# A change to a kernel

A Trainium2 kernel in raw Bass. Each change is traced through the code before it is run; then its result is given, and at the end why.

## The inputs

From the reference program:

~~~python
kernel_name = 'mk_gnn_resnorm_d1_gnn_r32_d9e19a'
~~~

The reference program's inputs, by name, type and shape:

~~~text
x: float32 [3125, 128]
src: int32 [50000]
dst: int32 [50000]
L0_gnn_q1_w: float32 [128, 256]
L0_gnn_q1_b: float32 [256]
L0_gnn_k1_w: float32 [128, 256]
L0_gnn_k1_b: float32 [256]
L0_gnn_v1_w: float32 [128, 256]
L0_gnn_v1_b: float32 [256]
L0_gnn_s1_w: float32 [128, 128]
L0_gnn_s1_b: float32 [128]
L0_gnn_q2_w: float32 [128, 256]
L0_gnn_q2_b: float32 [256]
L0_gnn_k2_w: float32 [128, 256]
L0_gnn_k2_b: float32 [256]
L0_gnn_v2_w: float32 [128, 256]
L0_gnn_v2_b: float32 [256]
L0_gnn_s2_w: float32 [128, 128]
L0_gnn_s2_b: float32 [128]
L0_gnn_lin1_w: float32 [128, 128]
L0_gnn_lin1_b: float32 [128]
L0_gnn_lin2_w: float32 [128, 128]
L0_gnn_lin2_b: float32 [128]
~~~

## The kernel

This version passes the check below. Parts that the changes do not touch are left out, as marked.

~~~python
import concourse.bass as bass
import numpy as np
from concourse import mybir
from concourse.alu_op_type import AluOpType as ALU
from contextlib import ExitStack
P = 128
NODES, EDGES, F, HEADS = 3125, 50000, 128, 2
CHUNKS = -(-EDGES // P)
BINS = -(-NODES // P)
SLOTS = BINS * P
PAD_NODE = SLOTS - 1
FULL = EDGES // P
TAIL = EDGES - FULL * P
CT = -(-CHUNKS // P)
SIZES = (26, 38) + 6 * (48,) + (40, 24)
STARTS = tuple(int(n) for n in np.cumsum((0,) + SIZES))
NBLK, BLK, STEPS = len(SIZES), max(SIZES), STARTS[-1]
RING = 98
UN = 4
BC = 8
GQ = 8
S_SLOTS = 9
DVE_EVERY = 8
TAIL_SLOTS = 24
NB = 3
G = 4
BR = G * HEADS + 2
ENDS = 65
MASK_TILE = 10
PE_AHEAD = 1
T_AHEAD = 2
NGR = -(-BINS // G)
C1 = F + 1
CW = HEADS * C1
ROW_SETS = -(-NBLK // G)
BIG = 1e30
EPS_LN = 1e-5
FAR = -1e4
BLOCK_OF = tuple(j for j in range(NBLK) for _ in range(SIZES[j]))
assert CHUNKS + BINS - 1 <= STEPS and STEPS % BC == 0
def group(g):
    k = min(G, BINS - g * G)
    return g * G, k, k * P
def program(nc, A, out):
    f32, i32, bf16 = mybir.dt.float32, mybir.dt.int32, mybir.dt.bfloat16
    ACT = mybir.ActivationFunctionType
    AX = mybir.AxisListType.X
    x_d, src_d, dst_d = A["x"], A["src"], A["dst"]
    h_d = nc.dram_tensor("h_rows", (SLOTS, F), f32, kind="Internal").ap()
    dl_d = nc.dram_tensor("local_dst_rows", (STEPS, P), bf16, kind="Internal").ap()
    ctx = ExitStack()
    with ctx:
        def sb(name, shape, dt=f32):
            return ctx.enter_context(nc.sbuf_tensor(name, shape, dt))
        def sem(name):
            return ctx.enter_context(nc.semaphore(name))
# ... lines 57 to 59 left out
        table = sb("table", [P, BINS, 3, CW], bf16)
        acc = sb("acc", [P, BINS, CW])
        def lender(whole):
            used = [0]
            def lend(shape, dt=f32):
                n = int(np.prod(shape))
                w = n // 2 if dt == bf16 else n
                v = whole[:, used[0]:used[0] + w]
                used[0] += w
                v = v if dt == f32 else v.bitcast(dt)
                if len(shape) == 2:
                    v = v.rearrange("p (a b) -> p a b", a=shape[0])
                if len(shape) == 3:
                    v = v.rearrange("p (a b c) -> p a b c", a=shape[0], b=shape[1])
                return v
# ... lines 75 to 80 left out
        before = tmp([CT, STEPS])
        sel = tmp([CT, STEPS])
        step_f = tmp([STEPS])
        step128 = tmp([STEPS])
# ... lines 85 to 95 left out
        dl_r = tmp([NBLK, P])[0:BLK]
        dl_rb = tmp([NBLK, P], bf16)[0:BLK]
        same = tmp([NBLK, P], bf16)[0:BLK]
        firsts = tmp([STEPS])[0:2]
        lasts = tmp([STEPS])[0:2]
        single = tmp([STEPS])[0:2]
        joined = tmp([STEPS])[0:2]
# ... lines 103 to 123 left out
        ndl_e = sb("ndl_e", [P, STEPS])
        bin_i = sb("bin_i", [1, STEPS], i32)
        link = sb("link", [2, STEPS + 1])
        linkneg = sb("linkneg", [2, STEPS + 1])
        carry_f = sb("carry_f", [2, STEPS])
        carry_b = sb("carry_b", [2, STEPS])
        seg_f = sb("seg_f", [BLK, NBLK, P], bf16)
        seg_b = sb("seg_b", [BLK, NBLK, P], bf16)
        in_last = sb("in_last", [BLK, NBLK, P], bf16)
        in_first = sb("in_first", [BLK, NBLK, P], bf16)
        first_hot = sb("first_hot", [P, NBLK])
        ident = sb("ident", [P, P])
        ones = sb("ones", [2, P])
# ... lines 137 to 139 left out
        part_f = sb("part_f", [P, 1])
# ... lines 141 to 173 left out
        ps = ctx.enter_context(nc.psum_tensor("ps", [P, 8, 512], f32))
        bank_t = [ps[:, i, :] for i in (0, 1, 2)]
        bank_u = [ps[:, i, :] for i in (3, 4, 5)]
        bank_s, bank_r = ps[:, 6, :], ps[:, 7, :]
# ... lines 178 to 182 left out
        SEMS = """pads_set consts_set edges_in x_in weights_in dve_step ident_ready sel_ready prep_mm
# ... lines 184 to 189 left out
        S = {n: sem(n) for n in SEMS}
# ... lines 191 to 194 left out
        banks = [bank_s, bank_r]
        block = ctx.enter_context(nc.Block())
        N_EDGE_DMA = 6 + CT
        N_WEIGHT_DMA = 2 * (5 + 2 + G + 2)
        PREP = 3 + ROW_SETS
        NAMES = [("q1", "q2"), ("k1", "k2"), ("v1", "v2"), ("s1", "s2"), ("lin1", "lin2")]
        AHEAD = {"ACT": 2, "DVE": 3}
        SCAN_LINKS = 9
        def chain(eng, s, base=0):
            n = [0]
            def link_(ins):
                n[0] += 1
                ins.then_inc(s, 1)
                eng.wait_ge(s, base + n[0])
            link_.n = n
            return link_
        def rev(t):
            return t[:, ::-1]
        def bins_of(etype, step):
            _, v = nc.values_load_multi_w_load_instructions(
                bin_i[0:1, step:step + UN], engines=[etype], min_val=0, max_val=BINS - 1,
                skip_runtime_bounds_check_because="a step's bin is step - chunk, within 0..24 by the staircase")
            return v
        def slots():
            t = c = 0
            while c < STEPS:
                j = next((j for j in range(NBLK) if 0 <= t - STARTS[j + 1] < S_SLOTS), None)
                k = max((j for j in range(NBLK) if STARTS[j + 1] + S_SLOTS <= t), default=None)
                n = 0
                if k is not None:
                    since, width = t - STARTS[k + 1] - S_SLOTS + 1, (SIZES + (TAIL_SLOTS,))[k + 1]
                    n = min(STARTS[k] + SIZES[k] * since // width, STARTS[k + 1]) - c
                yield (t if t < STEPS else None), ((j, t - STARTS[j + 1]) if j is not None else None), range(c, c + n)
                t, c = t + 1, c + n
        by_dve = [False] * STEPS
        for a, _, cs in slots():
            for c in cs:
                by_dve[c] = a is None or c % DVE_EVERY == 1
        def made(l, c, dve):
            return l * by_dve.count(dve) + by_dve[:c + 1].count(dve)
        @block.sync
        def _(sp):
# ... lines 237 to 241 left out
                sp.dma_start(t[0:FULL - three, CT - 1, :],
                             d[three * P:FULL * P].rearrange("(p e) -> p e", e=P)).then_inc(S["edges_in"], 16)
                sp.dma_start(t[FULL - three:FULL - three + 1, CT - 1, 0:TAIL],
                             d[FULL * P:EDGES].rearrange("(p e) -> p e", p=1)).then_inc(S["edges_in"], 16)
            with nc.allow_non_contiguous_dma(reason="one value of each chunk"):
                lastcol = dst_d[0:FULL * P].rearrange("(c e) -> c e", e=P)[:, P - 1:P]
                sp.dma_start(prev_i[1:P, 0:1], lastcol[0:P - 1, :]).then_inc(S["edges_in"], 16)
                for t in range(1, CT):
                    n = min(P, CHUNKS - t * P)
                    sp.dma_start(prev_i[0:n, t:t + 1],
                                 lastcol[t * P - 1:t * P - 1 + n, :]).then_inc(S["edges_in"], 16)
            sp.dma_start(x_rows[:, 0:BINS - 1, :],
                         x_d[0:(BINS - 1) * P, :].rearrange("(t p) f -> p t f", p=P)).then_inc(S["x_in"], 16)
            sp.dma_start(x_rows[0:NODES - (BINS - 1) * P, BINS - 1, :],
                         x_d[(BINS - 1) * P:NODES, :]).then_inc(S["x_in"], 16)
            for w in range(ROW_SETS):
                sp.wait_ge(S["rb_ready"], w + 1)
                for j in range(G * w, min(G * (w + 1), NBLK)):
                    sp.dma_start(dl_d[STARTS[j]:STARTS[j + 1], :], dl_rb[0:SIZES[j], j, :]).then_inc(rows_out[w], 16)
            dl_flat = dl_d.rearrange("(o s) e -> o (s e)", o=1)
            per_layer = STEPS // BC
            for l in range(2):
                for q in range(per_layer):
                    n = l * per_layer + q
                    if n >= 2:
                        sp.wait_ge(S["hot_t_ready"], (n - 1) * (BC // UN))
                    w = BLOCK_OF[(q + 1) * BC - 1] // G
                    if l == 0 and (q == 0 or w != BLOCK_OF[q * BC - 1] // G):
                        sp.wait_ge(rows_out[w], 16 * len(range(G * w, min(G * (w + 1), NBLK))))
                    sp.dma_start(dl_bc[:, n % 2, :],
                                 dl_flat[:, q * BC * P:(q + 1) * BC * P].to_broadcast([P, BC * P])
                                 ).then_inc(dl_in[n % 2], 16)
                if l == 0:
                    for g in range(NGR):
                        t0, k, _ = group(g)
                        sp.wait_ge(S["rows_read"], g + 1)
                        sp.dma_start(h_d.rearrange("(t p) f -> p t f", p=P)[:, t0:t0 + k, :],
                                     h_out[g % 2][:, 0:k, :]).then_inc(h_saved[g % 2], 16)
            for g in range(NGR):
                t0, k, _ = group(g)
# ... lines 282 to 285 left out
                else:
                    assert k == 1
                    sp.dma_start(out[t0 * P:NODES, :], x_rows[0:NODES - t0 * P, t0, :]).then_inc(S["y_out"], 16)
            sp.wait_ge(S["y_out"], 16 * NGR)
        @block.gpsimd
        def _(pool):
# ... lines 292 to 298 left out
            nc.gpsimd.memset(ends[:, :, :], 0.0)
            def iota(t, step, n, base_step):
                return nc.gpsimd.iota(t, [[step, n]], base=0, channel_multiplier=base_step,
                                      allow_small_or_imprecise_dtypes=True)
# ... lines 303 to 307 left out
            iota(col_f[:, :], 1, P, 0)
            iota(part_f[:, :], 0, 1, 1).then_inc(S["consts_set"], 1)
            nc.gpsimd.memset(gathered[:, :, F:C1], 1.0).then_inc(S["ones_set"], 1)
            pool.wait_ge(S["prep_copied"], 1)
            for l, rows in enumerate((x_d, h_d)):
                if l == 1:
# ... lines 314 to 327 left out
        def _(act):
# ... lines 329 to 332 left out
            with nc.allow_non_contiguous_dma(reason="biases as columns"):
                for l in range(2):
                    def bias(n):
                        return A[f"L0_gnn_{NAMES[n][l]}_b"]
                    for n, t in enumerate((bq, bk)):
                        act.dma_start(t[:, l, :], bias(n).rearrange("(h k) -> k h", h=HEADS)).then_inc(S["weights_in"], 16)
# ... lines 339 to 341 left out
                    for n in (3, 4):
                        act.dma_start(bias_rows[BR - 5 + n:BR - 4 + n, l, :].rearrange("o (t k) -> o t k", t=G),
                                      bias(n).rearrange("(o a k) -> o a k", o=1, a=1).to_broadcast([1, G, F])
                                      ).then_inc(S["weights_in"], 16)
            for m in range(4):
                act.wait_ge(S["weights_tp"], m + 1)
                nc.scalar.copy(wqT[:, m, :], bank_t[m % 2][:, 0:F])
                nc.scalar.copy(wkT[:, m, 0:F], bank_t[m % 2][:, F:2 * F]).then_inc(S["weights_tp_copied"], 1)
            def row_set(w):
                act.wait_ge(S["prep_copied"], w + 3)
                nc.scalar.copy(dl_rb[:, G * w:min(G * (w + 1), NBLK), :],
                               dl_r[:, G * w:min(G * (w + 1), NBLK), :]).then_inc(S["rb_ready"], 1)
            row_set(0)
            for m in range(4):
                l, h = divmod(m, 2)
                act.wait_ge(S["qk_mm"], m + 1)
                nc.scalar.mul(qk[:, l, h * C1:(h + 1) * C1], bank_u[m % 2][:, 0:C1], F ** -0.5)
                nc.scalar.mul(qk_bias[:, l, h * C1:(h + 1) * C1], bank_u[m % 2][:, 256:256 + C1],
                              F ** -0.5).then_inc(S["qk_ready"], 1)
            for g in range(NGR):
                t0, k, w = group(g)
                act.wait_ge(S["x_tp"], g + 1)
                nc.scalar.copy(xT[:, t0 * P:t0 * P + w], bank_x[g % 2][:, 0:w]).then_inc(S["xT_ready"], 1)
            for w in range(1, ROW_SETS):
                row_set(w)
            def split(l, k):
                n = l * BINS + k
                if k < BINS:
                    if l == 0 and k == MASK_TILE:
                        act.wait_ge(S["masks_ready"], 1)
                        for w in range(ROW_SETS):
                            act.wait_ge(rows_out[w], 16 * len(range(G * w, min(G * (w + 1), NBLK))))
                    if l == 1 and k == MASK_TILE:
                        for i in range(2):
                            act.wait_ge(h_saved[i], 16 * len(range(i, NGR, 2)))
                    act.wait_ge(S["t_mm"], n + 1)
                    nc.scalar.copy(table[:, k, 0, :], bank_u[n % NB][:, 0:CW]).then_inc(S["part1"], 1)
                if k >= 1:
                    act.wait_ge(S["left_ready"], n)
                    nc.scalar.copy(table[:, k - 1, 1, :], left[:, (n - 1) % 2, :]).then_inc(S["part2"], 1)
            def scan(l, j, piece):
                s, r = l * NBLK + j, SIZES[j]
                if piece == 0:
                    act.wait_ge(S["row_tp"], s + 1)
# ... lines 386 to 395 left out
            def far_apart(l, c):
                if l * STEPS + c >= UN:
                    act.wait_ge(S["whot_ready"], l * STEPS + c - UN + 1)
                nc.scalar.activation(apart[:, c % UN, :], col_b[:, :], ACT.Square,
                                     bias=ndl_e[:, c:c + 1]).then_inc(S["apart_act"], 1)
            def weigh(l, c):
                n, j = l * STEPS + c, BLOCK_OF[c]
                if c == STARTS[j]:
                    act.wait_ge(S["below_ready"], l * NBLK + j + 1)
                if by_dve[c]:
                    act.wait_ge(S["apart_dve"], made(l, c, True))
                else:
                    act.wait_ge(S["apart_act"], made(l, c, False))
                if n >= UN:
                    act.wait_ge(S["u_ready"], n - UN + 1)
                for h in range(HEADS):
                    o = c - STARTS[j]
                    last = nc.scalar.activation(whot[:, c % UN, h, :], apart[:, c % UN, :], ACT.Exp, scale=FAR,
                                                bias=below[:, j % 2, h, o:o + 1])
                last.then_inc(S["whot_ready"], 1)
            for l in range(2):
                for k in range(T_AHEAD + 1):
                    split(l, k)
                for a, s, cs in slots():
                    if a is not None and a + T_AHEAD + 1 <= BINS:
                        split(l, a + T_AHEAD + 1)
                    if s is not None:
                        scan(l, *s)
                    for c in cs:
                        for k in range(c + AHEAD["ACT"] if c else 0, min(c + AHEAD["ACT"] + 1, STEPS)):
                            if not by_dve[k]:
                                far_apart(l, k)
                        weigh(l, c)
                for g in range(NGR + 3):
                    if g < NGR:
                        t0, k, w = group(g)
                        m = l * NGR + g
                        act.wait_ge(S["uT_tp"], m + 1)
                        if g >= 2:
                            act.wait_ge(S["projected"], m - 1)
                        nc.scalar.copy(ratio[0:k * HEADS, g % 2, :], bank_w[0:k * HEADS, g % 2 * P:(g % 2 + 1) * P])
                        nc.scalar.copy(uT[g % 2][:, 0, 0:w], bank_x[g % 2][:, 0:w]).then_inc(S["uT_act"], 1)
                    if l == 0 and 2 <= g < NGR + 2:
                        q = g - 2
                        t0, k, w = group(q)
                        act.wait_ge(S["h_tp"], q + 1)
                        nc.scalar.copy(xT[:, t0 * P:t0 * P + w], bank_b[:, 0:w]).then_inc(S["hT_ready"], 1)
                    if l == 1 and 2 <= g < NGR + 2:
                        t0, k, _ = group(g - 2)
                        act.wait_ge(S["var_ready"], g - 1)
                        nc.scalar.activation(std[:, t0:t0 + k], vare[:, t0:t0 + k], ACT.Sqrt).then_inc(S["std_ready"], 1)
        @block.tensor
        def _(pe):
            PE = mybir.EngineType.PE
            pe.wait_ge(S["sel_ready"], 1)
            def prepare(r):
                if r >= 2:
                    pe.wait_ge(S["prep_copied"], r - 1)
                b = banks[r % 2]
                if r in (0, 1, PREP - 1):
                    src = {0: src_f, 1: ends}.get(r, dst_f)
                    for t in range(CT):
                        last = nc.tensor.matmul(b[0:ENDS if r == 1 else P, 0:STEPS], src[:, t, :], sel[:, t, :],
                                                start=(t == 0), stop=(t == CT - 1))
                else:
                    for j in range(G * (r - 2), min(G * (r - 1), NBLK)):
                        for t in range(CT):
                            last = nc.tensor.matmul(b[0:SIZES[j], (j % G) * P:(j % G + 1) * P],
                                                    sel[:, t, STARTS[j]:STARTS[j + 1]], dst_f[:, t, :],
                                                    start=(t == 0), stop=(t == CT - 1))
                last.then_inc(S["prep_mm"], 1)
            def x_tiles(g):
                t0, k, w = group(g)
                if g >= 2:
                    pe.wait_ge(S["xT_ready"], g - 1)
                for t in range(k):
                    last = nc.tensor.transpose(bank_x[g % 2][:, t * P:(t + 1) * P], x_rows[:, t0 + t, :], ident[:, :])
                last.then_inc(S["x_tp"], 1)
            prepare(0)
            prepare(1)
            pe.wait_ge(S["ident_ready"], 1)
            pe.wait_ge(S["weights_in"], 16 * N_WEIGHT_DMA)
            for m in range(4):
                l, h = divmod(m, 2)
                if m >= 2:
                    pe.wait_ge(S["weights_tp_copied"], m - 1)
                nc.tensor.transpose(bank_t[m % 2][:, 0:F], wq[:, l, h * F:(h + 1) * F], ident[:, :])
                nc.tensor.transpose(bank_t[m % 2][:, F:2 * F], wk[:, l, h * F:(h + 1) * F],
                                    ident[:, :]).then_inc(S["weights_tp"], 1)
            prepare(2)
            pe.wait_ge(S["wk_bias"], 1)
            for m in range(4):
                l, h = divmod(m, 2)
                pe.wait_ge(S["weights_tp_copied"], m + 1)
                if m >= 2:
                    pe.wait_ge(S["qk_ready"], m - 1)
                nc.tensor.matmul(bank_u[m % 2][:, 0:C1], wqT[:, m, :], wkT[:, m, :], start=True, stop=True)
                pe.wait_ge(S["bq_ready"], m + 1)
                nc.tensor.matmul(bank_u[m % 2][:, 256:256 + C1], bq_wide, wkT[:, m, :],
                                 start=True, stop=True).then_inc(S["qk_mm"], 1)
            pe.wait_ge(S["x_in"], 32)
            for g in range(NGR):
                x_tiles(g)
            for r in range(3, PREP):
                prepare(r)
            pe.wait_ge(S["prep_copied"], PREP)
            nc.tensor.matmul(bank_r[:, 0:STEPS], ones[0:1, :], firsts[0:1], start=True, stop=True
                             ).then_inc(S["first_mm"], 1)
            def make_t(l, k):
                n = l * BINS + k
                if l == 0 and k == 0:
                    pe.wait_ge(S["qk_ready"], 4)
                    pe.wait_ge(S["bias_ready"], 1)
                if k % G == 0:
                    pe.wait_ge(S[("xT_ready", "hT_ready")[l]], k // G + 1)
                if k == 0 and l == 1:
                    pe.wait_ge(S["rows_read"], NGR)
                    pe.wait_ge(S["hT_ready"], NGR)
                if n >= NB:
                    pe.wait_ge(S["left_ready"], n - NB + 1)
                nc.tensor.matmul(bank_u[n % NB][:, 0:CW], xT[:, k * P:(k + 1) * P], qk[:, l, :], start=True, stop=False)
                nc.tensor.matmul(bank_u[n % NB][:, 0:CW], ones_b[:, :], bias3[:, l, :],
                                 start=False, stop=True).then_inc(S["t_mm"], 1)
            def step_t(l, t, b):
                n = l * STEPS + t
                if t % UN == 0:
                    pe.wait_ge(S["hot_t_ready"], n // UN + 1)
                if n >= NB:
                    pe.wait_ge(S["alpha_ready"], n - NB + 1)
                for part in range(3):
                    last = nc.tensor.matmul(bank_t[n % NB][:, 0:CW], hot_t[:, n // UN % 2, t % UN, :],
                                            table[:, bass.ds(b, 1), part, :].rearrange("p o c -> p (o c)"),
                                            start=(part == 0), stop=(part == 2))
                last.then_inc(S["t_ready"], 1)
            def step_u(l, c):
                n = l * STEPS + c
                if n >= NB:
                    pe.wait_ge(S["u_added"], n - NB + 1)
                pe.wait_ge(S["whot_ready"], n + 1)
                for h in range(HEADS):
                    last = nc.tensor.matmul(bank_u[n % NB][:, h * C1:(h + 1) * C1], whot[:, c % UN, h, :],
                                            gathered[:, c % RING, :], start=True, stop=True)
                last.then_inc(S["u_ready"], 1)
            def scan(l, j, piece):
                s, r = l * NBLK + j, SIZES[j]
                if piece == 0:
                    pe.wait_ge(S["alpha_ready"], l * STEPS + STARTS[j + 1])
                    for h in range(HEADS):
                        last = nc.tensor.transpose(bank_s[0:r, h * P:(h + 1) * P], alpha[:, j % 2, h, 0:r], ident[:, :])
                    last.then_inc(S["row_tp"], 1)
                if piece == 2:
                    pe.wait_ge(S["m_end_ready"], s + 1)
                    for n in range(2):
                        last = nc.tensor.transpose(bank_r[0:2, n * 64:n * 64 + r], m_end[0:r, 2 * n:2 * n + 2],
                                                   ident[0:r, 0:r])
                    last.then_inc(S["m_end_tp"], 1)
                if piece == 4:
                    pe.wait_ge(S["link_m_ready"], s + 1)
                    for n in range(2):
                        last = nc.tensor.transpose(bank_r[0:r, 256 + 2 * n:258 + 2 * n], link_m[:, n, 0:r],
                                                   ident[0:2, 0:2])
                    last.then_inc(S["link_tp"], 1)
                if piece == 6:
                    pe.wait_ge(S["shrink_d_ready"], s + 1)
                    nc.tensor.matmul(bank_r[:, 300:302], ones[:, :], shrink_d[:, :],
                                     start=True, stop=True).then_inc(S["factor_mm"], 1)
                if piece == 7:
                    pe.wait_ge(S["off_ready"], s + 1)
                    for h in range(HEADS):
                        last = nc.tensor.transpose(bank_s[:, 256 + h * r:256 + (h + 1) * r], a_off[0:r, h, :],
                                                   ident[0:r, 0:r])
                    last.then_inc(S["off_tp"], 1)
            for l in range(2):
                for k in range(T_AHEAD + 2):
                    make_t(l, k)
                b = {}
                for a, s, cs in slots():
                    if a is not None:
                        if a + T_AHEAD + 2 < BINS:
                            make_t(l, a + T_AHEAD + 2)
                        for t in range(a + PE_AHEAD if a else 0, min(a + PE_AHEAD + 1, STEPS)):
                            if t % UN == 0:
                                b = bins_of(PE, t)
                            if t < BINS:
                                pe.wait_ge(S["part3"], l * BINS + t + 1)
                            step_t(l, t, b[t % UN])
                    if s is not None:
                        scan(l, *s)
                    for c in cs:
                        step_u(l, c)
                for g in range(NGR + 2):
                    if g < NGR:
                        t0, k, w = group(g)
                        m = l * NGR + g
                        pe.wait_ge(S["un_ready"], m + 1)
                        if g >= 1:
                            pe.wait_ge(S["uT_act"], m)
                            pe.wait_ge(S["uT_dve"], m)
                        nc.tensor.transpose(bank_w[0:k * HEADS, g % 2 * P:(g % 2 + 1) * P],
                                            u_n[g % 2][:, 0:k * HEADS, F], ident[:, :])
                        for h in range(HEADS):
                            for t in range(k):
                                last = nc.tensor.transpose((bank_x[g % 2], bank_h1)[h][:, t * P:(t + 1) * P],
                                                           u_n[g % 2][:, t * HEADS + h, 0:F], ident[:, :])
                        last.then_inc(S["uT_tp"], 1)
# ... lines 601 to 628 left out
        def _(dve):
            DVE = mybir.EngineType.DVE
            V = nc.vector
# ... lines 632 to 635 left out
            for k in (0, 32, 64):
                V.memset(ones_b[k:k + 1, :], 1.0)
            V.tensor_scalar(ident[:, :], col_f[:, :], part_f[:, 0:1], None, ALU.is_equal).then_inc(S["ident_ready"], 1)
            dve.wait_ge(S["edges_in"], 16 * N_EDGE_DMA)
            V.tensor_scalar(lastbin_i[:, :], dst_i[:, :, P - 1], 7, None, ALU.arith_shift_right)
# ... lines 641 to 663 left out
            V.memset(seg_f[:, :, 0:1], 0.0)
            V.memset(seg_b[:, :, 0:1], 0.0)
            def copied(r, ins):
                ins.then_inc(S["prep_copied"], 1)
            dve.wait_ge(S["prep_mm"], 1)
            copied(0, V.tensor_copy(src_e[:, :], bank_s[:, 0:STEPS]))
            dve.wait_ge(S["weights_in"], 16 * N_WEIGHT_DMA)
            V.tensor_copy(wkT[:, :, F], bk[:, :, :].rearrange("p l h -> p (l h)")).then_inc(S["wk_bias"], 1)
            V.tensor_copy(bq_wide, bq[:, 0, 0:1].to_broadcast([P, P])).then_inc(S["bq_ready"], 1)
            dve.wait_ge(S["prep_mm"], 2)
            V.tensor_tensor(bin_i[:, :], step_f[0:1], bank_r[64:65, 0:STEPS], ALU.subtract)
            V.tensor_tensor(firsts, bank_r[0:2, 0:STEPS], step128[0:2], ALU.subtract)
            copied(1, V.tensor_tensor(lasts, bank_r[32:34, 0:STEPS], step128[0:2], ALU.subtract))
            def row_set(w):
                dve.wait_ge(S["prep_mm"], w + 3)
                for j in range(G * w, min(G * (w + 1), NBLK)):
                    last = V.tensor_scalar(dl_r[0:SIZES[j], j, :],
                                           banks[w % 2][0:SIZES[j], (j % G) * P:(j % G + 1) * P],
                                           part128[0:SIZES[j], 0:1], float(STARTS[j] * P), ALU.subtract, ALU.subtract)
                copied(2 + w, last)
            row_set(0)
            for m in range(1, 4):
                dve.wait_ge(S["qk_mm"], m)
                V.tensor_copy(bq_wide, bq[:, m // 2, m % 2:m % 2 + 1].to_broadcast([P, P])
                              ).then_inc(S["bq_ready"], 1)
            V.tensor_tensor(wskip[:, :, :], wskip[:, :, :], wlin[:, :, :], ALU.add)
            dve.wait_ge(S["qk_ready"], 4)
            step(V.tensor_copy(bias3[0:65, :, :], qk_bias[0:65]))
            step(V.tensor_tensor(qk_bias[0:65], qk_bias[0:65], bias3[0:65, :, :], ALU.subtract))
            V.tensor_copy(bias3[32:33, :, :], qk_bias[32:33])
            step(V.tensor_copy(bias3[64:65, :, :], qk_bias[64:65]))
            step(V.tensor_tensor(qk_bias[64:65], qk_bias[64:65], bias3[64:65, :, :], ALU.subtract))
            V.tensor_copy(bias3[64:65, :, :], qk_bias[64:65]).then_inc(S["bias_ready"], 1)
            for w in range(1, ROW_SETS):
                row_set(w)
            dve.wait_ge(S["prep_mm"], PREP)
            copied(PREP - 1, V.tensor_tensor(ndl_e[:, :], step128, banks[(PREP - 1) % 2][:, 0:STEPS], ALU.subtract))
            dve.wait_ge(S["prep_copied"], PREP)
            def penalty(o, i):
                return V.tensor_scalar(o, i, 1.0, BIG, ALU.subtract, ALU.mult)
            V.tensor_tensor(same[:, :, 0:P - 1], dl_r[:, :, 1:P], dl_r[:, :, 0:P - 1], ALU.is_equal)
            V.tensor_tensor(in_last[:, :, :], dl_r, dl_r[:, :, P - 1:P].to_broadcast([BLK, NBLK, P]), ALU.is_equal)
            V.tensor_tensor(in_first[:, :, :], dl_r, dl_r[:, :, 0:1].to_broadcast([BLK, NBLK, P]), ALU.is_equal)
            V.tensor_tensor(link[:, 1:STEPS], lasts[:, 0:STEPS - 1], firsts[:, 1:STEPS], ALU.is_equal)
            step(V.tensor_tensor(single, firsts, lasts, ALU.is_equal))
            penalty(seg_f[:, :, 1:P], same[:, :, 0:P - 1])
            penalty(seg_b[:, :, 1:P], same[:, :, P - 2::-1])
            penalty(linkneg[:, :], link[:, :])
            V.tensor_tensor(carry_f[:, :], link[:, 0:STEPS], single, ALU.mult)
            step(V.tensor_tensor(joined, link[:, 1:STEPS + 1], single, ALU.mult))
            penalty(in_last[:, :, :], in_last[:, :, :])
            penalty(in_first[:, :, :], in_first[:, :, :])
            penalty(carry_f[:, :], carry_f[:, :])
            step(penalty(carry_b[:, :], rev(joined)))
            def split(l, k):
                n = l * BINS + k
                if k < BINS:
                    dve.wait_ge(S["part1"], n + 1)
                    if n >= 2:
                        dve.wait_ge(S["part3"], n - 1)
                    V.tensor_tensor(left[:, n % 2, :], bank_u[n % NB][:, 0:CW], table[:, k, 0, :],
                                    ALU.subtract).then_inc(S["left_ready"], 1)
                if k >= 1:
                    dve.wait_ge(S["part2"], n)
                    V.tensor_tensor(table[:, k - 1, 2, :], left[:, (n - 1) % 2, :], table[:, k - 1, 1, :],
                                    ALU.subtract).then_inc(S["part3"], 1)
            dve.wait_ge(S["first_mm"], 1)
            for j in range(NBLK):
                last = V.tensor_scalar(first_hot[:, j:j + 1], bank_r[:, STARTS[j]:STARTS[j] + 1], part_f[:, 0:1], None,
                                       ALU.is_equal)
            last.then_inc(S["masks_ready"], 1)
            def one_hot_t(q):
                n = q // (BC // UN)
                part = q % (BC // UN)
                if part == 0:
                    dve.wait_ge(dl_in[n % 2], 16 * (n // 2 + 1))
                V.tensor_scalar(hot_t[:, q % 2, :, :].rearrange("p k e -> p (k e)"),
                                dl_bc[:, n % 2, part * UN * P:(part + 1) * UN * P], part_f[:, 0:1], None,
                                ALU.is_equal).then_inc(S["hot_t_ready"], 1)
            def step_alpha(l, t):
                n, j = l * STEPS + t, BLOCK_OF[t]
                if n >= UN:
                    dve.wait_ge(S["alpha_ready"], n - UN + 1)
                dve.wait_ge(got[n % GQ], 16 * (n // GQ + 1))
                dve.wait_ge(S["t_ready"], n + 1)
                for h in range(HEADS):
                    last = V.scalar_tensor_tensor(
                        out=junk[:, t % UN, h, :], in0=bank_t[n % NB][:, h * C1:(h + 1) * C1], scalar=1.0,
                        in1=gathered[:, t % RING, :], op0=ALU.mult, op1=ALU.mult,
                        accum_out=alpha[:, j % 2, h, t - STARTS[j]:t - STARTS[j] + 1])
                last.then_inc(S["alpha_ready"], 1)
            def far_apart(l, c):
                n = l * STEPS + c
                if n >= UN:
                    dve.wait_ge(S["whot_ready"], n - UN + 1)
                V.tensor_scalar(apart[:, c % UN, :], ncol_b[:, :], ndl_e[:, c:c + 1], None,
                                ALU.not_equal).then_inc(S["apart_dve"], 1)
            def step_add(l, c, b):
                n = l * STEPS + c
                if n >= 1:
                    dve.wait_ge(S["u_added"], n)
                dve.wait_ge(S["u_ready"], n + 1)
                bin_acc = acc[:, bass.ds(b, 1), :].rearrange("p o c -> p (o c)")
                V.tensor_tensor(bin_acc, bank_u[n % NB][:, 0:CW], bin_acc, ALU.add).then_inc(S["u_added"], 1)
            def scan(l, j, piece):
# ... lines 769 to 778 left out
                if piece == 3:
# ... lines 780 to 788 left out
                    ln(V.scalar_tensor_tensor(out=drop[:, 0:1], in0=run_b[:, BLK - r:BLK - r + 1], scalar=run_f[:, 0:1],
                                              in1=run_f[:, 0:1], op0=ALU.max, op1=ALU.subtract))
                    V.tensor_tensor(drop[:, 1:2], drop[:, 0:1], link[:, p0:p0 + 1], ALU.mult).then_inc(S["drop_ready"], 1)
                    ln(V.tensor_copy(run_f[:, 0:1], run_f[:, r:r + 1]))
                if piece == 5:
# ... lines 794 to 796 left out
                    V.tensor_scalar(shrink_d[:, :], ident[0:2, 0:2], shrink[:, 0:1], None,
                                    ALU.mult).then_inc(S["shrink_d_ready"], 1)
                    for h in range(HEADS):
                        V.tensor_tensor_scan(max_f[0:r, h, :], seg_f[0:r, j, :], a_row[0:r, h, :],
# ... lines 801 to 804 left out
                if piece == 6:
                    dve.wait_ge(S["scan_step"], s * SCAN_LINKS + 6)
                    ln(V.tensor_tensor(max_s[0:r, :, :], max_f[0:r, :, :], max_b[0:r, :, :], ALU.max))
                    V.tensor_tensor(a_off[0:r, :, :], a_row[0:r, :, :], max_s[0:r, :, :], ALU.subtract
                                    ).then_inc(S["off_ready"], 1)
                if piece == 7:
                    dve.wait_ge(S["factor_mm"], s + 1)
                    ln(V.tensor_scalar(shrink_1[:, :], bank_r[:, 300:302], 1.0, None, ALU.subtract))
                    V.tensor_scalar(factor[:, :], shrink_1[:, :], first_hot[:, j:j + 1], 1.0,
                                    ALU.mult, ALU.add).then_inc(S["scan_step"], 1)
            def rescale(l, j, b):
                s = l * NBLK + j
                dve.wait_ge(S["scan_step"], (s + 1) * SCAN_LINKS)
                if s > 0:
                    dve.wait_ge(S["u_added"], l * STEPS + STARTS[j])
                for h in range(HEADS):
                    o = acc[:, bass.ds(b, 1), h * C1:(h + 1) * C1].rearrange("p o c -> p (o c)")
                    last = V.tensor_scalar(o, o, factor[:, h:h + 1], None, ALU.mult)
                last.then_inc(S["ends_ready"], 1)
                dve.wait_ge(S["ends_ready"], s + 1)
            step(V.memset(run_f[:, 0:1], -BIG))
            for l in range(2):
                if l == 1:
                    step(V.memset(run_f[:, 0:1], -BIG))
                for k in range(T_AHEAD + 1):
                    split(l, k)
                dve.wait_ge(S["ones_set"], l + 1)
                q0 = l * (STEPS // UN)
                one_hot_t(q0)
                for a, s, cs in slots():
                    if a is not None:
                        if a + T_AHEAD + 1 <= BINS:
                            split(l, a + T_AHEAD + 1)
                        if a < BINS:
                            V.memset(acc[:, a, :], 0.0).then_inc(S["acc_clear"], 1)
                        if a % UN == 1 and a // UN + 1 < STEPS // UN:
                            one_hot_t(q0 + a // UN + 1)
                        step_alpha(l, a)
                    if s is not None:
                        scan(l, *s)
                    for c in cs:
                        if c == 0:
                            dve.wait_ge(S["acc_clear"], (l + 1) * BINS)
                        else:
                            step_add(l, c - 1, b[(c - 1) % UN])
                        for k in range(c + AHEAD["DVE"] if c else 0, min(c + AHEAD["DVE"] + 1, STEPS)):
                            if by_dve[k]:
                                far_apart(l, k)
                        if c % UN == 0:
                            b = bins_of(DVE, c)
                        if c in STARTS:
                            rescale(l, BLOCK_OF[c], b[c % UN])
                step_add(l, STEPS - 1, b[UN - 1])
                dve.wait_ge(S["u_added"], (l + 1) * STEPS)
                def normalise(g):
                    t0, k, _ = group(g)
                    m = l * NGR + g
                    sums = acc[:, t0:t0 + k, :].rearrange("p t (h c) -> p (t h) c", h=HEADS)
                    d, r = den[:, g, 0:2 * k], rden[:, g, 0:2 * k]
                    if g >= 2:
                        dve.wait_ge(S["uT_tp"], m - 1)
                    ln = chain(dve, S["node_step"], 2 * m)
                    ln(V.tensor_scalar(d, sums[:, :, F], 1e-16, float(HEADS), ALU.add, ALU.mult))
                    ln(V.reciprocal(r, d))
                    V.tensor_tensor(u_n[g % 2][:, 0:2 * k, :], sums,
                                    r.rearrange("p (t o) -> p t o", o=1).to_broadcast([P, 2 * k, C1]),
                                    ALU.mult).then_inc(S["un_ready"], 1)
                normalise(0)
                for g in range(NGR + 3):
# ... lines 874 to 912 left out
_INS = ["x", "src", "dst"] + [f"L0_gnn_{n}_{k}" for n in ("q1", "k1", "v1", "s1", "q2", "k2", "v2", "s2", "lin1", "lin2")
                              for k in ("w", "b")]
def kernel(**inputs):
# ... lines 916 to 921 left out
    for name in _INS:
        a = _np.ascontiguousarray(inputs[name])
        arrays[f"in_{name}"] = a
        args[name] = nc.dram_tensor(f"in_{name}", a.shape, _mybir.dt.from_np(a.dtype), kind="ExternalInput").ap()
    out = nc.dram_tensor("out", (NODES, F), _mybir.dt.float32, kind="ExternalOutput").ap()
# ... lines 927 to 930 left out
~~~

## The check

Each version is built for the chip and then run in the instruction-level simulator with its race detector on. The run must end, and the outputs must be finite and agree with the reference within bounds. A version can fail by a data race, a semaphore race, a deadlock, NaN or inf, wrong values, a read of memory that it has not written, or a refusal by the build. The simulator fills memory that was never written with NaN and refuses most reads of bytes that still belong to an earlier tile.

## Change 1, to the kernel above

~~~diff
--- before.py
+++ after.py
@@ -26,9 +26,10 @@
 G = 4
 BR = G * HEADS + 2
 ENDS = 65
-MASK_TILE = 10
+MASK_TILE = 12
 PE_AHEAD = 1
 T_AHEAD = 2
+LATE_ROWS, LATE_DST, LATE_MASKS = 1, 6, 7
 NGR = -(-BINS // G)
 C1 = F + 1
 CW = HEADS * C1
@@ -38,6 +39,8 @@
 FAR = -1e4
 BLOCK_OF = tuple(j for j in range(NBLK) for _ in range(SIZES[j]))
 assert CHUNKS + BINS - 1 <= STEPS and STEPS % BC == 0
+assert LATE_ROWS + 2 * (ROW_SETS - 1) < LATE_DST and LATE_MASKS + T_AHEAD + 2 <= MASK_TILE
+assert LATE_MASKS + 1 + BINS <= SIZES[0] + S_SLOTS
 def group(g):
     k = min(G, BINS - g * G)
     return g * G, k, k * P
@@ -254,15 +257,19 @@
                          x_d[0:(BINS - 1) * P, :].rearrange("(t p) f -> p t f", p=P)).then_inc(S["x_in"], 16)
             sp.dma_start(x_rows[0:NODES - (BINS - 1) * P, BINS - 1, :],
                          x_d[(BINS - 1) * P:NODES, :]).then_inc(S["x_in"], 16)
-            for w in range(ROW_SETS):
+            def store_rows(w):
                 sp.wait_ge(S["rb_ready"], w + 1)
                 for j in range(G * w, min(G * (w + 1), NBLK)):
                     sp.dma_start(dl_d[STARTS[j]:STARTS[j + 1], :], dl_rb[0:SIZES[j], j, :]).then_inc(rows_out[w], 16)
+            store_rows(0)
             dl_flat = dl_d.rearrange("(o s) e -> o (s e)", o=1)
             per_layer = STEPS // BC
             for l in range(2):
                 for q in range(per_layer):
                     n = l * per_layer + q
+                    if l == 0 and q == 2:
+                        for w in range(1, ROW_SETS):
+                            store_rows(w)
                     if n >= 2:
                         sp.wait_ge(S["hot_t_ready"], (n - 1) * (BC // UN))
                     w = BLOCK_OF[(q + 1) * BC - 1] // G
@@ -362,8 +369,6 @@
                 t0, k, w = group(g)
                 act.wait_ge(S["x_tp"], g + 1)
                 nc.scalar.copy(xT[:, t0 * P:t0 * P + w], bank_x[g % 2][:, 0:w]).then_inc(S["xT_ready"], 1)
-            for w in range(1, ROW_SETS):
-                row_set(w)
             def split(l, k):
                 n = l * BINS + k
                 if k < BINS:
@@ -417,6 +422,10 @@
                 for k in range(T_AHEAD + 1):
                     split(l, k)
                 for a, s, cs in slots():
+                    if l == 0:
+                        for w in range(1, ROW_SETS):
+                            if a == LATE_ROWS + 2 * w - 1:
+                                row_set(w)
                     if a is not None and a + T_AHEAD + 1 <= BINS:
                         split(l, a + T_AHEAD + 1)
                     if s is not None:
@@ -496,11 +505,16 @@
             pe.wait_ge(S["x_in"], 32)
             for g in range(NGR):
                 x_tiles(g)
-            for r in range(3, PREP):
-                prepare(r)
-            pe.wait_ge(S["prep_copied"], PREP)
-            nc.tensor.matmul(bank_r[:, 0:STEPS], ones[0:1, :], firsts[0:1], start=True, stop=True
-                             ).then_inc(S["first_mm"], 1)
+            def late_prepare(a):
+                for w in range(1, ROW_SETS):
+                    if a == LATE_ROWS + 2 * (w - 1):
+                        prepare(2 + w)
+                if a == LATE_DST - 1:
+                    prepare(PREP - 1)
+                if a == LATE_MASKS:
+                    pe.wait_ge(S["prep_copied"], PREP)
+                    nc.tensor.matmul(bank_r[:, 0:STEPS], ones[0:1, :], firsts[0:1], start=True, stop=True
+                                     ).then_inc(S["first_mm"], 1)
             def make_t(l, k):
                 n = l * BINS + k
                 if l == 0 and k == 0:
@@ -570,6 +584,8 @@
                     make_t(l, k)
                 b = {}
                 for a, s, cs in slots():
+                    if l == 0:
+                        late_prepare(a)
                     if a is not None:
                         if a + T_AHEAD + 2 < BINS:
                             make_t(l, a + T_AHEAD + 2)
@@ -694,27 +710,6 @@
             step(V.tensor_copy(bias3[64:65, :, :], qk_bias[64:65]))
             step(V.tensor_tensor(qk_bias[64:65], qk_bias[64:65], bias3[64:65, :, :], ALU.subtract))
             V.tensor_copy(bias3[64:65, :, :], qk_bias[64:65]).then_inc(S["bias_ready"], 1)
-            for w in range(1, ROW_SETS):
-                row_set(w)
-            dve.wait_ge(S["prep_mm"], PREP)
-            copied(PREP - 1, V.tensor_tensor(ndl_e[:, :], step128, banks[(PREP - 1) % 2][:, 0:STEPS], ALU.subtract))
-            dve.wait_ge(S["prep_copied"], PREP)
-            def penalty(o, i):
-                return V.tensor_scalar(o, i, 1.0, BIG, ALU.subtract, ALU.mult)
-            V.tensor_tensor(same[:, :, 0:P - 1], dl_r[:, :, 1:P], dl_r[:, :, 0:P - 1], ALU.is_equal)
-            V.tensor_tensor(in_last[:, :, :], dl_r, dl_r[:, :, P - 1:P].to_broadcast([BLK, NBLK, P]), ALU.is_equal)
-            V.tensor_tensor(in_first[:, :, :], dl_r, dl_r[:, :, 0:1].to_broadcast([BLK, NBLK, P]), ALU.is_equal)
-            V.tensor_tensor(link[:, 1:STEPS], lasts[:, 0:STEPS - 1], firsts[:, 1:STEPS], ALU.is_equal)
-            step(V.tensor_tensor(single, firsts, lasts, ALU.is_equal))
-            penalty(seg_f[:, :, 1:P], same[:, :, 0:P - 1])
-            penalty(seg_b[:, :, 1:P], same[:, :, P - 2::-1])
-            penalty(linkneg[:, :], link[:, :])
-            V.tensor_tensor(carry_f[:, :], link[:, 0:STEPS], single, ALU.mult)
-            step(V.tensor_tensor(joined, link[:, 1:STEPS + 1], single, ALU.mult))
-            penalty(in_last[:, :, :], in_last[:, :, :])
-            penalty(in_first[:, :, :], in_first[:, :, :])
-            penalty(carry_f[:, :], carry_f[:, :])
-            step(penalty(carry_b[:, :], rev(joined)))
             def split(l, k):
                 n = l * BINS + k
                 if k < BINS:
@@ -727,11 +722,42 @@
                     dve.wait_ge(S["part2"], n)
                     V.tensor_tensor(table[:, k - 1, 2, :], left[:, (n - 1) % 2, :], table[:, k - 1, 1, :],
                                     ALU.subtract).then_inc(S["part3"], 1)
-            dve.wait_ge(S["first_mm"], 1)
-            for j in range(NBLK):
-                last = V.tensor_scalar(first_hot[:, j:j + 1], bank_r[:, STARTS[j]:STARTS[j] + 1], part_f[:, 0:1], None,
-                                       ALU.is_equal)
-            last.then_inc(S["masks_ready"], 1)
+            def penalty(o, i):
+                return V.tensor_scalar(o, i, 1.0, BIG, ALU.subtract, ALU.mult)
+            def masks():
+                V.tensor_tensor(same[:, :, 0:P - 1], dl_r[:, :, 1:P], dl_r[:, :, 0:P - 1], ALU.is_equal)
+                V.tensor_tensor(in_last[:, :, :], dl_r, dl_r[:, :, P - 1:P].to_broadcast([BLK, NBLK, P]), ALU.is_equal)
+                V.tensor_tensor(in_first[:, :, :], dl_r, dl_r[:, :, 0:1].to_broadcast([BLK, NBLK, P]), ALU.is_equal)
+                V.tensor_tensor(link[:, 1:STEPS], lasts[:, 0:STEPS - 1], firsts[:, 1:STEPS], ALU.is_equal)
+                step(V.tensor_tensor(single, firsts, lasts, ALU.is_equal))
+                penalty(seg_f[:, :, 1:P], same[:, :, 0:P - 1])
+                penalty(seg_b[:, :, 1:P], same[:, :, P - 2::-1])
+                penalty(linkneg[:, :], link[:, :])
+                V.tensor_tensor(carry_f[:, :], link[:, 0:STEPS], single, ALU.mult)
+                step(V.tensor_tensor(joined, link[:, 1:STEPS + 1], single, ALU.mult))
+                penalty(in_last[:, :, :], in_last[:, :, :])
+                penalty(in_first[:, :, :], in_first[:, :, :])
+                penalty(carry_f[:, :], carry_f[:, :])
+                step(penalty(carry_b[:, :], rev(joined)))
+            def first_hots():
+                dve.wait_ge(S["first_mm"], 1)
+                for j in range(NBLK):
+                    last = V.tensor_scalar(first_hot[:, j:j + 1], bank_r[:, STARTS[j]:STARTS[j] + 1], part_f[:, 0:1], None,
+                                           ALU.is_equal)
+                last.then_inc(S["masks_ready"], 1)
+            def late_prepare(a):
+                for w in range(1, ROW_SETS):
+                    if a == LATE_ROWS + 2 * w - 1:
+                        row_set(w)
+                if a == LATE_DST:
+                    dve.wait_ge(S["prep_mm"], PREP)
+                    copied(PREP - 1, V.tensor_tensor(ndl_e[:, :], step128, banks[(PREP - 1) % 2][:, 0:STEPS],
+                                                     ALU.subtract))
+                if a == LATE_MASKS:
+                    dve.wait_ge(S["prep_copied"], PREP)
+                    masks()
+                if a == LATE_MASKS + 1:
+                    first_hots()
             def one_hot_t(q):
                 n = q // (BC // UN)
                 part = q % (BC // UN)
@@ -832,11 +858,13 @@
                 q0 = l * (STEPS // UN)
                 one_hot_t(q0)
                 for a, s, cs in slots():
+                    if l == 0:
+                        late_prepare(a)
                     if a is not None:
                         if a + T_AHEAD + 1 <= BINS:
                             split(l, a + T_AHEAD + 1)
-                        if a < BINS:
-                            V.memset(acc[:, a, :], 0.0).then_inc(S["acc_clear"], 1)
+                        if 0 <= a - LATE_MASKS - 1 < BINS:
+                            V.memset(acc[:, a - LATE_MASKS - 1, :], 0.0).then_inc(S["acc_clear"], 1)
                         if a % UN == 1 and a // UN + 1 < STEPS // UN:
                             one_hot_t(q0 + a // UN + 1)
                         step_alpha(l, a)
~~~

### Trace

1. Hunks in order.
 - Constants: MASK_TILE 10 to 12; LATE_ROWS, LATE_DST, LATE_MASKS = 1, 6, 7; two asserts.
 - sync: `store_rows(0)` stays early, `store_rows(1)` and `(2)` move to q == 2 of layer 0 (`rb_ready`, `rows_out`, `dl_d`, `dl_rb`).
 - ACT: `row_set(1..2)` moves into the slot loop.
 - PE: `prepare(3..5)` and the `first_mm` matmul move into the loop (banks 6 and 7, `prep_copied`, `prep_mm`).
 - DVE: row sets, `ndl_e`, masks and `first_hot` move into the loop; the `acc` memsets go from slots 0..24 to slots 8..32.

2. Numbers. STARTS = 0, 26, 64, 112, 160, 208, 256, 304, 352, 392, 416; NBLK = 10, STEPS = 416, ROW_SETS = 3, PREP = 6, BINS = 25. Asserts: 1+4 = 5 < 6; 7+4 = 11 <= 12; 7+1+25 = 33 <= 26+9 = 35. All hold.

3. Schedule by slot, layer 0.
 - PE: `prepare(3)` at 1, `prepare(4)` at 3, `prepare(5)` at 5, `first_mm` at 7.
 - DVE: `row_set(1)` at 2, `row_set(2)` at 4, `ndl_e` at 6, masks at 7, `first_hots` at 8.
 - ACT: `row_set(1)` at 2, `row_set(2)` at 4.
 `a` is None only past slot 415, where no comparison matches.

4. Do the two preparation banks stay ordered? `prepare(r)` waits `prep_copied >= r-1`. r = 3 writes bank_r after count 2 (the `lasts` read). r = 4 writes bank_s after count 3 (`row_set(0)`). r = 5 writes bank_r after count 4 (`row_set(1)`, banks[1]). `first_mm` writes bank_r after count 6, the `ndl_e` read. DVE reads with `prep_mm` 4, 5, 6 and `first_mm` 1. Counts rise in program order on one engine each.

5. Can the scan meet those banks? Scan of block 0 starts at t = 26. PE's first scan write to bank_s waits `alpha_ready` 26, which DVE posts after slot 8, hence after `first_hots` has read bank_r. Loop matmuls at slots 0..8 use bank_t (0..2) and bank_u (3..5). The Trainium skill makes collisions a matter of bank and quadrant; these banks are disjoint.

6. Is there a cycle of waits in slots 0..9? Before the loop PE makes tiles 0..3; ACT and DVE split 0..2, giving `part3` = 2.
 - PE slot 0: `make_t(4)` needs `left_ready` 2, step_t 0 and 1 need `part3` 1 and 2. Met.
 - PE slot 1: `prepare(3)` needs count 2, already given. `make_t(5)` needs `left_ready` 3; step_t(2) needs `part3` 3 from DVE slot 0's split(3).
 - DVE slot 2: `prep_mm` 4 came from PE slot 1. ACT slot 2 needs `prep_copied` 4, just posted by DVE before its split(5) wants ACT.
 - PE slot 3: count 3. DVE and ACT slot 4: `prep_mm` 5, then `prep_copied` 5.
 - PE slot 5: count 4. DVE slot 5 needs `t_ready` 6, which PE issued in slot 4. DVE slot 6: `prep_mm` 6.
 - PE slot 7 needs count 6. PE slot 6 supplied step_t(7) and `make_t(10)`, so DVE can reach slot 6 with nothing from PE slot 7.
 - DVE slot 8: `first_mm`, from the start of PE slot 7.
 - ACT slot 9: split(12) waits `masks_ready`, posted at DVE slot 8, whose preceding splits stop at 10.
 No cycle.

7. Could sync and ACT block each other? Sync issues q = 0 and 1 after `rows_out[0]`, with no `hot_t_ready` wait. At q = 2 it stores sets 1 and 2, on `rb_ready` 2 and 3 (ACT slots 2 and 4), before its own `hot_t_ready` 2 wait. ACT's slot-9 wait on all `rows_out` is thus served. DVE first needs chunk n = 2 for one-hot group 4, at slot 13. The first read of set 1 is q = 20 (steps 160..167, BLOCK_OF 4), behind `rows_out[1]` = 64. Each `rows_out[w]` is awaited only at its full total, so partial DMA counts cannot mislead.

8. Do removed waits leave a read bare? PE formerly held `prep_copied` 6 before the loop. At slot 0 PE loads `bin_i` through `bins_of(PE, 0)`, before the `part3` wait. Who orders it? `make_t(0)` waits `bias_ready`, which DVE posts after the `bin_i` write and several `step` waits; DVE is strict FIFO. `ones_b` and `bias3` are closed by the same wait.

9. Are borrowed bytes overwritten too soon? `lender` hands out parts of larger buffers; lines 75 to 95 hide which. ACT's wait at MASK_TILE and the moved memset suggest table tiles from MASK_TILE on, and `acc`.
 - Table: tile 12 is first written by ACT at slot 9 after `masks_ready` and all `rows_out`. That covers DVE's reads of `dl_r`, `firsts`, `lasts`, PE's reads of `sel`, `dst_f`, `firsts`, and the DMA reads of `dl_rb`. DVE writes tile 12 later still. Tiles 0..11 may be written earlier; a borrow that still started at tile 10 would be hit, but that line is unseen.
 - acc: first memset at slot 8 follows `first_hots` and its `first_mm` wait, hence every `prepare`, the `step128` read at slot 6 (PE waits `prep_copied` 6 before `first_mm`), and ACT's `row_set(2)` at slot 4, which precedes the `part1` that DVE awaited at slot 7.

10. Space of the shrunken table borrow: tiles 12..24 hold 13*387 = 5031 fp32 words against 5805 before. The printed late group (`dl_r` 1280, `dl_rb` 640, `same` 640, four rows of 416 = 1664) is 4224. The full sum cannot be formed; nothing printed overflows.

11. Is `acc` cleared in time? Slots 8..32 write tiles 0..24. The first c = 0 comes at t = 26+9 = 35, where DVE waits `acc_clear` 25 (50 in layer 1). In layer 1 the clear follows layer 0's `normalise` in DVE order.

12. Masks and consumers: `ndl_e` is read by ACT's `far_apart` from slot 35, after its `masks_ready` wait. `seg_f`, `link`, `carry_f` and `first_hot` are read in scans from slot 26 on. Within `masks()` the `step` waits keep their places: `single` before `carry_f`, `joined` before `carry_b`; the in-place penalties of `in_last` come after the first. `dl_r` is guarded by `prep_copied` 6. The count in `step` follows call order, so the earlier `run_f` memset merely takes a lower number.

13. Weighing. No fault follows from the printed lines. The riskiest new access is the writing of table tile 12 and of `acc` while preparation temporaries are still live; ACT's `masks_ready` and `rows_out` waits and DVE's `first_mm` wait at slot 8 close it. The remaining doubt is the unseen placement and room of the borrowed buffers under MASK_TILE = 12. The forecast is that the version passes.

Verdict before the run: it passes the check (chance of passing: 82 in 100).

### Result

The version passed the check.

## Why change 1 passed

A near version deadlocked:

~~~text
DeadlockException: Deadlock detected!
simulate(): machine quiescent with 18 timeline(s) still parked — deadlock:
  core 0 I-34238: parked on SemWait { wait: SyncWait { sync_type: semaphore, id: 178, ant_name: Some("dl_in0"), wait_mode: sem_ge_imm, wait_value: Some(16), wait_reg: None }, receive_overhead_ns: 7 }
  core 0 I-4380: parked on SemWait { wait: SyncWait { sync_type: semaphore, id: 158, ant_name: Some("left_ready"), wait_mode: sem_ge_imm, wait_value: Some(4), wait_reg: None }, receive_overhead_ns: 8 }
[cut]
~~~

From that version to this one:

~~~diff
--- before.py
+++ after.py
@@ -258,8 +258,9 @@
             sp.dma_start(x_rows[0:NODES - (BINS - 1) * P, BINS - 1, :],
                          x_d[(BINS - 1) * P:NODES, :]).then_inc(S["x_in"], 16)
-            for w in range(ROW_SETS):
+            def store_rows(w):
                 sp.wait_ge(S["rb_ready"], w + 1)
                 for j in range(G * w, min(G * (w + 1), NBLK)):
                     sp.dma_start(dl_d[STARTS[j]:STARTS[j + 1], :], dl_rb[0:SIZES[j], j, :]).then_inc(rows_out[w], 16)
+            store_rows(0)
             dl_flat = dl_d.rearrange("(o s) e -> o (s e)", o=1)
             per_layer = STEPS // BC
@@ -267,4 +268,7 @@
                 for q in range(per_layer):
                     n = l * per_layer + q
+                    if l == 0 and q == 2:
+                        for w in range(1, ROW_SETS):
+                            store_rows(w)
                     if n >= 2:
                         sp.wait_ge(S["hot_t_ready"], (n - 1) * (BC // UN))
~~~

The riskiest move is sending the later row stores through the slot loop, because sync both stores rows and loads `dl_bc`. DVE runs `one_hot_t(q0)` before its loop, and that waits `dl_in[0]` for 16.

In the near version sync first ran all of `for w in range(ROW_SETS)`, so it waited `rb_ready` 2 before any `dl_bc` load. `rb_ready` 2 comes from ACT's `row_set(1)` in slot 2, which waits `prep_copied` 4. DVE posts that in its own slot 2, behind the `dl_in[0]` wait. The circle closes.

The message fits: one wait is `dl_in0` at 16. The other, `left_ready` at 4, is likely ACT in slot 1, where `split(l, 4)` needs a fourth `left`; DVE's pre-loop splits give three. The message names no engines.

Here only `store_rows(0)` precedes the loads. Chunks q = 0 and 1 go out, serving one-hot groups 0 to 3 (before the loop and in slots 1, 5, 9). Sync then waits `rb_ready` 2 and 3, which need only slots 2 and 4. Chunk 2 is needed at slot 13, and sync reaches it after those stores.

The rule comes from the code: a semaphore wait holds everything later on that engine's stream. The pass settles nothing about the chip.

The trace in hindsight. The forecast was right. Step 7 decided it: sync issues q = 0 and 1 before waiting `rb_ready` 2 and 3. It did not name the pre-loop `one_hot_t(q0)` wait on `dl_in[0]`, the link that deadlocked the near version.

Step 11 is false: "The first c = 0 comes at t = 26+9 = 35". At 35, `SIZES[k] * since // width` is 26*1//38 = 0; at 36 it is 52//38 = 1, so c = 0 comes at slot 36.

Step 12 is false likewise: "from slot 35"; `far_apart` starts at slot 36. Neither changes the finding.

Steps 9 and 10 guessed the placement and room of the borrowed buffers, and step 12 the counting in `step`, all on left-out lines. The pass settles these for the simulator.

To carry over. When preparation work moves into a pipelined loop, check each engine that carries both its stores and the loop's first loads: a wait for the moved work must not stand before the load that lets the loop reach that work.
